# Feed-forward quantisation stage: integer products as int32 on GpSimd, with the surrounding quantising steps redistributed between ScalarE and VectorE

A Trainium2 kernel in raw Bass, reviewed for correctness before it was run.

## The reference

~~~python
import numpy as np
import jax
import jax.numpy as jnp
def _softmax(x, axis=-1):
    return jax.nn.softmax(x, axis=axis)
def _gelu(x):
    return jax.nn.gelu(x, approximate=True)
def _silu(x):
    return jax.nn.silu(x)
def _sigmoid(x):
    return jax.nn.sigmoid(x)
def _layernorm(x, axis=-1, eps=1e-05):
    m = jnp.mean(x, axis=axis, keepdims=True)
    v = jnp.var(x, axis=axis, keepdims=True)
    return (x - m) / jnp.sqrt(v + eps)
def _scatter_add(tgt, idx, src, axis=0):
    return tgt.at[idx].add(src)
def _segment_sum(src, seg, n):
    return jax.ops.segment_sum(src, seg, n)
kernel_name = 'mk_decoder_postln_d1_seqx_r4_e13aba'
def setup_inputs(seed: int=0):
    np.random.seed(seed)
    _w = jnp.asarray
    def _rec_inputs():
        import jax
        import jax.numpy as jnp
        _rk = jax.random.key(seed)
        x = -0.0002928 + 1 * jax.random.normal(jax.random.fold_in(_rk, 1), (32, 112, 256), jnp.float32)
        _lenS = 112 - jax.random.randint(jax.random.fold_in(_rk, 7), (32,), 0, max(1, 112 // 4) + 1, jnp.int32)
        _lenS2 = 375 - jax.random.randint(jax.random.fold_in(_rk, 8), (32,), 0, max(1, 375 // 4) + 1, jnp.int32)
        _ctx_1024P = jax.random.normal(jax.random.fold_in(_rk, 11), (32, 16, 256), jnp.float32)
        _ctx_1024c = jax.random.dirichlet(jax.random.fold_in(_rk, 511), 0.3 * jnp.ones((16,), jnp.float32), (32, 375))
        _ctx_1024t = jnp.einsum('bsk,bkd->bsd', _ctx_1024c, _ctx_1024P)
        _ctx_1024t = _ctx_1024t * jax.lax.rsqrt(jnp.mean(jnp.square(_ctx_1024t)) + 1e-12) * 0.953939
        ctx_1024 = -1.39393e-06 + 0.999914 * (_ctx_1024t + 0.3 * jax.random.normal(jax.random.fold_in(_rk, 611), (32, 375, 256), jnp.float32))
        return (x, ctx_1024)
    x, ctx_1024 = _rec_inputs()
    def _L0_attn_setup():
        import jax, jax.numpy as jnp
        import numpy as np
        D_MODEL = 256
        N_HEADS = 16
        HEAD_DIM = D_MODEL // N_HEADS
        BATCH = 2
        SEQ = 512
        def _alibi_bias(seq_len, n_heads, dtype):
            slopes = 1.0 / 2.0 ** (jnp.arange(n_heads, dtype=dtype) / n_heads)
            rel = jnp.arange(seq_len, dtype=dtype)[None, :] - jnp.arange(seq_len, dtype=dtype)[:, None]
            return slopes[:, None, None] * rel[None, :, :]
        key = jax.random.key(seed)
        ks = jax.random.split(key, 9)
        s = 0.02
        return {'x': jax.random.normal(ks[0], (BATCH, SEQ, D_MODEL), dtype=jnp.float32), 'Wq': jax.random.normal(ks[1], (D_MODEL, D_MODEL), dtype=jnp.float32) * s, 'bq': jnp.zeros((D_MODEL,), dtype=jnp.float32), 'Wk': jax.random.normal(ks[2], (D_MODEL, D_MODEL), dtype=jnp.float32) * s, 'bk': jnp.zeros((D_MODEL,), dtype=jnp.float32), 'Wv': jax.random.normal(ks[3], (D_MODEL, D_MODEL), dtype=jnp.float32) * s, 'bv': jnp.zeros((D_MODEL,), dtype=jnp.float32), 'Wo': jax.random.normal(ks[4], (D_MODEL, D_MODEL), dtype=jnp.float32) * s, 'bo': jnpp_zeros() if False else jnp.zeros((D_MODEL,), dtype=jnp.float32)}
    _L0_attn_all = _L0_attn_setup()
    _L0_attn_in = {k: v for k, v in _L0_attn_all.items() if k in ('Wq', 'bq', 'Wk', 'bk', 'Wv', 'bv', 'Wo', 'bo')}
    del _L0_attn_all
    def _L0_xattn_setup():
        import jax, jax.numpy as jnp
        import numpy as np
        import math
        D_MODEL = 256
        N_HEADS = 16
        D_HEAD = D_MODEL // N_HEADS
        key = jax.random.key(seed)
        ks = jax.random.split(key, 11)
        N, L, S = (2, 512, 512)
        inp = {'queries': jax.random.normal(ks[0], (N, L, D_MODEL), dtype=jnp.float32), 'keys': jax.random.normal(ks[1], (N, S, D_MODEL), dtype=jnp.float32), 'values': jax.random.normal(ks[2], (N, S, D_MODEL), dtype=jnp.float32), 'Wq': jax.random.normal(ks[3], (D_MODEL, N_HEADS * D_HEAD), dtype=jnp.float32) / math.sqrt(D_MODEL), 'bq': jnp.zeros((N_HEADS * D_HEAD,), dtype=jnp.float32), 'Wk': jax.random.normal(ks[4], (D_MODEL, N_HEADS * D_HEAD), dtype=jnp.float32) / math.sqrt(D_MODEL), 'bk': jnp.zeros((N_HEADS * D_HEAD,), dtype=jnp.float32), 'Wv': jax.random.normal(ks[5], (D_MODEL, N_HEADS * D_HEAD), dtype=jnp.float32) / math.sqrt(D_MODEL), 'bv': jnp.zeros((N_HEADS * D_HEAD,), dtype=jnp.float32), 'Wo': jax.random.normal(ks[6], (N_HEADS * D_HEAD, D_MODEL), dtype=jnp.float32) / math.sqrt(N_HEADS * D_HEAD), 'bo': jnp.zeros((D_MODEL,), dtype=jnp.float32)}
        return inp
    _L0_xattn_all = _L0_xattn_setup()
    _L0_xattn_in = {k: v for k, v in _L0_xattn_all.items() if k in ('Wq', 'bq', 'Wk', 'bk', 'Wv', 'bv', 'Wo', 'bo')}
    del _L0_xattn_all
    def _L0_ffn_setup():
        import jax, jax.numpy as jnp
        import numpy as np
        BLOCK = 32
        W_BITS = 4
        ACT_BITS = 16
        def act_qdq(x):
            qmax = 2.0 ** (ACT_BITS - 1) - 1.0
            scale = jnp.maximum(jnp.max(jnp.abs(x)) / qmax, 1e-12)
            return jnp.clip(jnp.round(x / scale), -qmax - 1.0, qmax) * scale
        def fixed_qdq_u16(x):
            scale = 1.0 / 65536.0
            return jnp.clip(jnp.round(x / scale), 0.0, 65535.0) * scale
        def lpbq_dequant(w):
            O, I = w.shape
            qmax = 2.0 ** (W_BITS - 1) - 1.0
            wb = w.reshape(O, I // BLOCK, BLOCK)
            s = jnp.maximum(jnp.max(jnp.abs(wb), axis=-1, keepdims=True) / qmax, 1e-12)
            wq = jnp.clip(jnp.round(wb / s), -qmax - 1.0, qmax) * s
            return wq.reshape(O, I)
        key = jax.random.key(seed)
        k1, k2, k3, k4 = jax.random.split(key, 4)
        B, S, H, I = (2, 1024, 256, 768)
        x = jax.random.normal(k1, (B, S, H), jnp.float32)
        w_gate = jax.random.normal(k2, (I, H), jnp.float32) * 0.02
        w_up = jax.random.normal(k3, (I, H), jnp.float32) * 0.02
        w_down = jax.random.normal(k4, (H, I), jnp.float32) * 0.02
        return {'x': x, 'w_gate': w_gate, 'w_up': w_up, 'w_down': w_down}
    _L0_ffn_all = _L0_ffn_setup()
    _L0_ffn_in = {k: v for k, v in _L0_ffn_all.items() if k in ('w_gate', 'w_up', 'w_down')}
    del _L0_ffn_all
    return {'x': x, 'ctx_1024': ctx_1024, 'L0_attn_Wq': _L0_attn_in['Wq'], 'L0_attn_bq': _L0_attn_in['bq'], 'L0_attn_Wk': _L0_attn_in['Wk'], 'L0_attn_bk': _L0_attn_in['bk'], 'L0_attn_Wv': _L0_attn_in['Wv'], 'L0_attn_bv': _L0_attn_in['bv'], 'L0_attn_Wo': _L0_attn_in['Wo'], 'L0_attn_bo': _L0_attn_in['bo'], 'L0_xattn_Wq': _L0_xattn_in['Wq'], 'L0_xattn_bq': _L0_xattn_in['bq'], 'L0_xattn_Wk': _L0_xattn_in['Wk'], 'L0_xattn_bk': _L0_xattn_in['bk'], 'L0_xattn_Wv': _L0_xattn_in['Wv'], 'L0_xattn_bv': _L0_xattn_in['bv'], 'L0_xattn_Wo': _L0_xattn_in['Wo'], 'L0_xattn_bo': _L0_xattn_in['bo'], 'L0_ffn_w_gate': _L0_ffn_in['w_gate'], 'L0_ffn_w_up': _L0_ffn_in['w_up'], 'L0_ffn_w_down': _L0_ffn_in['w_down']}
def reference(x, ctx_1024, L0_attn_Wq, L0_attn_bq, L0_attn_Wk, L0_attn_bk, L0_attn_Wv, L0_attn_bv, L0_attn_Wo, L0_attn_bo, L0_xattn_Wq, L0_xattn_bq, L0_xattn_Wk, L0_xattn_bk, L0_xattn_Wv, L0_xattn_bv, L0_xattn_Wo, L0_xattn_bo, L0_ffn_w_gate, L0_ffn_w_up, L0_ffn_w_down):
    import jax
    import jax.numpy as jnp
    def _L0_attn_ref(x, Wq, bq, Wk, bk, Wv, bv, Wo, bo):
        import jax, jax.numpy as jnp
        import numpy as np
        D_MODEL = 256
        N_HEADS = 16
        HEAD_DIM = D_MODEL // N_HEADS
        BATCH = 2
        SEQ = 512
        def _alibi_bias(seq_len, n_heads, dtype):
            slopes = 1.0 / 2.0 ** (jnp.arange(n_heads, dtype=dtype) / n_heads)
            rel = jnp.arange(seq_len, dtype=dtype)[None, :] - jnp.arange(seq_len, dtype=dtype)[:, None]
            return slopes[:, None, None] * rel[None, :, :]
        B, S, D = x.shape
        H, Hd = (N_HEADS, HEAD_DIM)
        scale = Hd ** (-0.5)
        Q = (x @ Wq + bq).reshape(B, S, H, Hd)
        K = (x @ Wk + bk).reshape(B, S, H, Hd)
        V = (x @ Wv + bv).reshape(B, S, H, Hd)
        scores = jnp.einsum('bqhd,bkhd->bhqk', Q, K) * scale
        scores = scores + _alibi_bias(S, H, x.dtype)[None]
        attn = jax.nn.softmax(scores, axis=-1)
        out = jnp.einsum('bhqk,bkhd->bqhd', attn, V).reshape(B, S, D)
        return out @ Wo + bo
    def _L0_xattn_ref(queries, keys, values, Wq, bq, Wk, bk, Wv, bv, Wo, bo):
        import jax, jax.numpy as jnp
        import numpy as np
        import math
        D_MODEL = 256
        N_HEADS = 16
        D_HEAD = D_MODEL // N_HEADS
        N, L, _ = queries.shape
        S = keys.shape[1]
        H, D = (N_HEADS, D_HEAD)
        q = (queries @ Wq + bq).reshape(N, L, H, D)
        k = (keys @ Wk + bk).reshape(N, S, H, D)
        v = (values @ Wv + bv).reshape(N, S, H, D)
        sm = jnp.einsum('nlhd,nshd->nlhs', q, k) / math.sqrt(D)
        sm = jax.nn.softmax(sm, axis=1)
        attn = jnp.einsum('nlhs,nshd->nlhd', sm, v).reshape(N, L, H * D)
        return attn @ Wo + bo
    def _L0_ffn_ref(x, w_gate, w_up, w_down):
        import jax, jax.numpy as jnp
        import numpy as np
        BLOCK = 32
        W_BITS = 4
        ACT_BITS = 16
        def act_qdq(x):
            qmax = 2.0 ** (ACT_BITS - 1) - 1.0
            scale = jnp.maximum(jnp.max(jnp.abs(x)) / qmax, 1e-12)
            return jnp.clip(jnp.round(x / scale), -qmax - 1.0, qmax) * scale
        def fixed_qdq_u16(x):
            scale = 1.0 / 65536.0
            return jnp.clip(jnp.round(x / scale), 0.0, 65535.0) * scale
        def lpbq_dequant(w):
            O, I = w.shape
            qmax = 2.0 ** (W_BITS - 1) - 1.0
            wb = w.reshape(O, I // BLOCK, BLOCK)
            s = jnp.maximum(jnp.max(jnp.abs(wb), axis=-1, keepdims=True) / qmax, 1e-12)
            wq = jnp.clip(jnp.round(wb / s), -qmax - 1.0, qmax) * s
            return wq.reshape(O, I)
        x = act_qdq(x)
        up = act_qdq(x @ lpbq_dequant(w_up).T)
        gate = act_qdq(x @ lpbq_dequant(w_gate).T)
        sig = fixed_qdq_u16(jax.nn.sigmoid(gate))
        gate = act_qdq(gate * sig)
        o = act_qdq(gate * up)
        return o @ lpbq_dequant(w_down).T
    x = _layernorm(x + _L0_attn_ref(x, L0_attn_Wq, L0_attn_bq, L0_attn_Wk, L0_attn_bk, L0_attn_Wv, L0_attn_bv, L0_attn_Wo, L0_attn_bo), axis=-1)
    x = _layernorm(x + _L0_xattn_ref(x, ctx_1024, ctx_1024, L0_xattn_Wq, L0_xattn_bq, L0_xattn_Wk, L0_xattn_bk, L0_xattn_Wv, L0_xattn_bv, L0_xattn_Wo, L0_xattn_bo), axis=-1)
    x = _layernorm(x + _L0_ffn_ref(x, L0_ffn_w_gate, L0_ffn_w_up, L0_ffn_w_down), axis=-1)
    return x
_drawn_inputs = setup_inputs
def setup_inputs(seed=0):
    import zlib
    import numpy as np
    out = dict(_drawn_inputs(seed))
    spreads = {'L0_attn_bq': (0.0, 2.0),
     'L0_attn_bk': (0.0, 2.0),
     'L0_attn_bv': (0.0, 0.548),
     'L0_attn_bo': (0.0, 0.1),
     'L0_xattn_bq': (0.0, 2.0),
     'L0_xattn_bk': (0.0, 0.1),
     'L0_xattn_bv': (0.0, 0.1),
     'L0_xattn_bo': (0.0, 0.1)}
    factors = {'L0_attn_Wq': 8.0, 'L0_attn_Wk': 8.0}
    for name, (base, spread) in spreads.items():
        noise = np.random.default_rng([zlib.crc32(name.encode()), seed]).standard_normal(out[name].shape)
        drawn = base * np.exp(spread * noise) if base else spread * noise
        out[name] = jnp.asarray(drawn.astype(out[name].dtype))
    for name, factor in factors.items():
        out[name] = (out[name] * factor).astype(out[name].dtype)
    return out
~~~

## The kernel before

This version passed the check below.

Parts that the change does not touch are left out, as marked.

~~~python
from contextlib import ExitStack
import numpy as np
import concourse.bass as bass
from concourse import mybir
F32 = mybir.dt.float32
F32R = mybir.dt.float32r
BF16 = mybir.dt.bfloat16
I16 = mybir.dt.int16
U16 = mybir.dt.uint16
ALU = mybir.AluOpType
ACT = mybir.ActivationFunctionType
AX = mybir.AxisListType
B, L, S, D = 32, 112, 375, 256
H, HD = 16, 16
P = 128
KT = D // P
OCT, QUAD = 8, 4
NC = 3
C = S // NC
SP = S + 1
NU = KT * NC
BY_HEAD = (1, 4)
SHIFTED = tuple(u for u in range(NU) if u not in BY_HEAD)
NSH = len(SHIFTED)
NBH = len(BY_HEAD)
QW = QUAD * L
HALF_ROWS = QUAD * HD
BANK = 512
SCALE = HD ** -0.5
EPS = 1e-5
F = 768
FT = F // P
GT = 4 * L
NG = B * L // GT
QBLK = 32
QMAX = 2.0 ** 15 - 1.0
WMAX = 2.0 ** 3 - 1.0
TINY = 1e-12
SIGQ = 65536.0
LOW = 15
HIGH = -16
STAGES = 7
FIRST = 1 - STAGES
LOOP_FROM = 2
LOOP_PAIRS = (B - STAGES - LOOP_FROM) // 2
LOOP_TO = LOOP_FROM + 2 * LOOP_PAIRS
WORK_USES = (
    (("x2T", 1), ("K0", 4), ("V0", 4), ("Vs", 5), ("PT1", 5), ("Ks", 6), ("Qx", 4), ("K1", 4), ("PT2", 5), ("AVs0", 5)),
    (("AVs1", 4), ("Os", 4), ("Ox", 2), ("V1", 4), ("PT0", 5), ("xT", 6), ("x1T", 4), ("Qs", 6), ("V2", 4), ("ctxT0", 5),
     ("PT3", 5), ("ctxT1", 5)),
)
SLOT_USES = (
# ... lines 53 to 55 left out
WORK_OF = {use: bank for bank, uses in enumerate(WORK_USES) for use, _ in uses}
SLOT_OF = {unit: slot for slot, uses in enumerate(SLOT_USES) for unit, _ in uses}
# ... lines 58 to 104 left out
def decoder(nc, a, out, x2_dram):
    with ExitStack() as persist:
        def keep(name, shape, dt=F32):
            return persist.enter_context(nc.sbuf_tensor(name, shape, dt))
# ... lines 109 to 118 left out
class AttentionConstants:
    def __init__(self, ctx, nc, a, x2T_all):
        def sb(name, shape, dt=F32):
            return ctx.enter_context(nc.sbuf_tensor(name, shape, dt))
        self.a = a
        self.const_ld = ctx.enter_context(nc.semaphore("const_ld"))
        self.cleared = ctx.enter_context(nc.semaphore("alibi_cleared"))
# ... lines 126 to 142 left out
        N_CONST = len(names) + len(columns) + len(rows) + 8
# ... lines 144 to 175 left out
def quantise_weights(nc, a, ident, wT, w_down, constants):
    NB = KT * F // QBLK
    with ExitStack() as ctx:
        def sb(name, shape, dt=F32):
            return ctx.enter_context(nc.sbuf_tensor(name, shape, dt))
        def sem(name):
            return ctx.enter_context(nc.semaphore(name))
# ... lines 183 to 189 left out
        bank = [ctx.enter_context(nc.psum_tensor(f"wbank{p}", [P, BANK], F32)) for p in range(2)]
        HALF = F // 2
        N_FILLS = 2 * KT
# ... lines 193 to 204 left out
        def _(dve):
# ... lines 206 to 211 left out
            for e, n in enumerate(load_order):
# ... lines 213 to 215 left out
                dve.wait_ge(step_done, 4 * e + 1)
                dve.tensor_scalar(scale[n][:], scale[n][:], 1.0 / WMAX, TINY, ALU.mult, ALU.max).then_inc(step_done, 1)
                dve.wait_ge(step_done, 4 * e + 2)
                dve.reciprocal(inverse[n][:], scale[n][:]).then_inc(step_done, 1)
                dve.wait_ge(step_done, 4 * e + 3)
                dve.tensor_tensor(quant[n][:], raw[n][:],
                                  inverse[n][:].rearrange("p (b o) -> p b o", o=1).broadcast_to([P, NB, QBLK]),
                                  ALU.mult).then_inc(step_done, 1)
                dve.wait_ge(step_done, 4 * e + 4)
                dst = value[n][:] if n in value else w_down[:].rearrange("p t (b e) -> p (t b) e", e=QBLK)
                dve.tensor_tensor(dst, quant[n][:],
                                  scale[n][:].rearrange("p (b o) -> p b o", o=1).broadcast_to([P, NB, QBLK]),
                                  ALU.mult).then_inc(value_done, 1)
                if n == "w_down":
                    for f in range(N_FILLS):
# ... lines 231 to 259 left out
def attention(nc, a, ident, x2T_all, xmax_all, x2_dram, constants):
    with ExitStack() as ctx:
        def sb(name, shape, dt=F32):
            return ctx.enter_context(nc.sbuf_tensor(name, shape, dt))
        def sem(name):
            return ctx.enter_context(nc.semaphore(name))
# ... lines 266 to 312 left out
        score = [ctx.enter_context(nc.psum_tensor(f"score{p}", [P, 2, BANK], F32)) for p in range(2)]
        work = [ctx.enter_context(nc.psum_tensor(f"work{p}", [P, BANK], F32)) for p in range(2)]
        outX = ctx.enter_context(nc.psum_tensor("outX", [P, KT, 2 * L], F32))
        maxT = ctx.enter_context(nc.psum_tensor("maxT", [P, BANK], F32))
# ... lines 317 to 352 left out
        def wait_fill(eng, *uses):
            for bank, (n, use) in latest_of_banks(uses):
                eng.wait_ge(filled[bank], n.fills(use) + 1)
        def wait_drain(eng, *uses):
            for bank, (n, use) in latest_of_banks(uses):
                eng.wait_ge(drained[bank], n.fills(use) + 1)
        block = ctx.enter_context(nc.Block())
        @block.sync
# ... lines 361 to 440 left out
        def _(act):
            act.wait_ge(const_ld, constants.LOADED)
            act.activation(warm[:, 0:1], mask8[:, 0:1], ACT.Exp)
            for n in ("xWk", "xWv"):
                act.activation(split[n][0][:], w[n], ACT.Copy).then_inc(consts, 1)
            act.activation(sel[:], sel_raw, ACT.Copy).then_inc(consts, 1)
            def exp_self(n, t):
                act.wait_ge(nmax_s_done, n.times(KT, t + 1))
# ... lines 449 to 471 left out
            def copy_max(n, u):
                i = SHIFTED.index(u)
                act.wait_ge(nmaxT_done, n.shifts(i + 1))
                wait(act, shifted, n.shifts(i - 1))
                act.activation(nmaxT[(n.par * NSH + i) % 2][:, 0:C], maxT[:, 0:C], ACT.Copy).then_inc(nmaxT_copied, 1)
            def hi_with_bias(n, use, dst, bias, done):
                wait_fill(act, (n, use))
# ... lines 479 to 491 left out
            def drain_copy(n, use, dst, rows_, cols, readers):
                b = WORK_OF[use]
                wait_fill(act, (n, use), *((n.back(1), r) for r in readers))
                act.activation(dst, work[b][0:rows_, 0:cols], ACT.Copy).then_inc(drained[b], 1)
            def copy_xT(n):
                drain_copy(n, "xT", xT[:].rearrange("p k l -> p (k l)"), P, KT * L, ("Ks", "Qs", "Vs"))
# ... lines 498 to 510 left out
            def even_self(n, t):
# ... lines 512 to 514 left out
                act.activation(evenT[:, t, :], work[WORK_OF[use]][:, 0:L], ACT.Copy,
                               scale=even_odd[:, 0:1]).then_inc(even_s, 1)
            def even_cross(n):
                act.wait_ge(av_done, n.times(NU, NU))
                wait(act, oxT_done, n.back(1).times(1, 1))
                act.activation(evenX[:], outX[:, :, 0:L], ACT.Copy, scale=even_odd[:, 0:1]).then_inc(even_x, 1)
            def hi_context(n, k):
                use = f"ctxT{k}"
                last = [(n.back(1), u) for u in ("K1", "V2")] if k == 0 else []
                wait_fill(act, (n, use), *last)
                act.activation(ctxT[0][:, k, 0:S], work[WORK_OF[use]][:, 0:S], ACT.Copy).then_inc(ctx_hi, 1)
            def hi_keys_cross(n, m):
                use = f"K{m}"
# ... lines 528 to 591 left out
        def _(dve):
            dve.wait_ge(const_ld, constants.LOADED)
            for n in ("aWq", "xWq"):
                dve.tensor_scalar(w[n][:], w[n][:], SCALE, None, ALU.mult).then_inc(consts, 1)
            for n in ("abq", "xbq"):
                dve.tensor_scalar(bcol[n][:], bcol[n][:], SCALE, None, ALU.mult).then_inc(consts, 1)
            dve.wait_ge(consts, 13)
            for n in ("xWk", "xWv"):
# ... lines 600 to 606 left out
            def sum_cross(n, u):
                p = u % 2
                dve.wait_ge(exp_c, n.times(NU, u + 1))
                dve.tensor_reduce(Zc[p][:], Px[p][:], AX.X, ALU.add).then_inc(z_c, 1)
            def reciprocal_cross(n, u):
                if u in BY_HEAD:
# ... lines 613 to 625 left out
            def max_cross(n, u):
# ... lines 627 to 635 left out
                dve.tensor_reduce(dst,
                                  score[SLOT_OF[f"C{u}"]][0:C, :, 0:QW].rearrange("s q (h l) -> s q h l", h=QUAD),
                                  AX.X, ALU.max, negate=True).then_inc(done, 1)
            def max_self(n, t):
                dve.wait_ge(scores_s, n.times(KT, t + 1))
                wait(dve, exp_s, n.back(1).times(KT, t + 1))
                dve.tensor_reduce(nmax_s[:, OCT * t:OCT * (t + 1)].rearrange("s (q h) -> s q h", q=2),
                                  score[SLOT_OF[f"S{t}"]][0:L, :, 0:QW].rearrange("s q (h l) -> s q h l", h=QUAD),
                                  AX.X, ALU.max, negate=True).then_inc(nmax_s_done, 1)
            def lo_with_bias(n, use, dst, hi, bias, hi_sem):
                b = WORK_OF[use]
# ... lines 647 to 678 left out
            def pick_self(n, t):
                dve.wait_ge(even_s, n.times(KT, t + 1))
                dve.scalar_tensor_tensor(sumT[:, t, :], work[WORK_OF[f"AVs{t}"]][:, L:2 * L], even_odd[:, 1:2],
                                         evenT[:, t, :], ALU.mult, ALU.add).then_inc(sum_s, 1)
            def divide_self(n, t):
                b = WORK_OF[f"AVs{t}"]
# ... lines 685 to 688 left out
            def pick_cross(n):
                dve.wait_ge(even_x, n.times(1, 1))
                wait_fill(dve, (n.back(1), "Ox"))
                dve.scalar_tensor_tensor(OxT[:], outX[:, :, L:2 * L], even_odd[:, 1:2], evenX[:],
                                         ALU.mult, ALU.add).then_inc(oxT_done, 1)
            def residual(n, k):
                use, sum_, add = (("Os", r1, xb), ("Ox", r2, x1b[n.par]))[k]
# ... lines 696 to 706 left out
            def add_eps(n, k):
                dve.wait_ge(mv_done[k], n.times(1, 1))
                dve.tensor_scalar(vare[k][:], mv[k][:, 1:2], EPS, None, ALU.add).then_inc(var_done[k], 1)
            def norm_self(n):
                dve.wait_ge(rstd_done[0], n.times(1, 1))
# ... lines 712 to 825 left out
        def _(pe):
# ... lines 827 to 832 left out
            def fill(n, use, *sources):
                bank = WORK_OF[use]
                wait_drain(pe, *((n, s) for s in sources if WORK_OF[s] != bank))
                wait(pe, drained[bank], n.fills(use))
                return work[bank]
            def wait_slot(n, unit):
                last, batch = next(before(SLOT_USES[SLOT_OF[unit]], unit, n.off), (None, None))
                if last is not None:
                    old = Batch(n.pair, batch)
                    kind, u = last[0], int(last[1:])
                    wait(pe, *((exp_s, old.times(KT, u + 1)) if kind == "S" else (exp_c, old.times(NU, u + 1))))
            def three(dst, lhs, rhs, first, last):
                pe.matmul(dst, lhs[0], rhs[0], start=first, stop=False)
                pe.matmul(dst, lhs[0], rhs[1], start=False, stop=False)
                return pe.matmul(dst, lhs[1], rhs[0], start=False, stop=last)
            def row_halves(dst, lhs, rhs, t, cols, first):
                for i, (a, b) in enumerate(((0, 0), (0, 1), (1, 0))):
                    for q in range(2):
# ... lines 851 to 1045 left out
def feed_forward(nc, out, x2_dram, ident, x2T_all, xmax_all, wT, w_down):
    with ExitStack() as keep:
        def sb(name, shape, dt=F32):
            return keep.enter_context(nc.sbuf_tensor(name, shape, dt))
        U = sb("U", [P, NG, FT, GT])
# ... lines 1051 to 1056 left out
        with ExitStack() as parts:
            xh = [[parts.enter_context(nc.sbuf_tensor(f"xq{q}_{p}", [P, KT, GT], F32R)) for p in ("hi", "lo")]
# ... lines 1059 to 1061 left out
class GlobalMax:
    def __init__(self, ctx, nc, name, ones, ident, bank):
        self.ones, self.ident, self.bank = ones, ident, bank
        self.diag = ctx.enter_context(nc.sbuf_tensor(f"{name}_diag", [P, P], F32))
        self.col = ctx.enter_context(nc.sbuf_tensor(f"{name}_col", [P, 1], F32))
        self.top = ctx.enter_context(nc.sbuf_tensor(f"{name}_top", [P, 1], F32))
        self.col_done = ctx.enter_context(nc.semaphore(f"{name}_col_done"))
        self.diag_done = ctx.enter_context(nc.semaphore(f"{name}_diag_done"))
        self.spread = ctx.enter_context(nc.semaphore(f"{name}_spread"))
        self.top_done = ctx.enter_context(nc.semaphore(f"{name}_top_done"))
    def vector(self, dve, maxima):
        self.spread_out(dve, maxima)
        self.gather(dve)
    def spread_out(self, dve, maxima):
        dve.tensor_reduce(self.col[:], maxima, AX.X, ALU.max).then_inc(self.col_done, 1)
        dve.wait_ge(self.col_done, 1)
        dve.tensor_scalar(self.diag[:], self.ident[:], self.col[:, 0:1], None, ALU.mult).then_inc(self.diag_done, 1)
    def gather(self, dve):
        dve.wait_ge(self.spread, 1)
        dve.tensor_reduce(self.top[:], self.bank, AX.X, ALU.max).then_inc(self.top_done, 1)
        dve.wait_ge(self.top_done, 1)
    def tensor(self, pe):
        pe.wait_ge(self.diag_done, 1)
        pe.matmul(self.bank, self.ones[:], self.diag[:], start=True, stop=True).then_inc(self.spread, 1)
HG = FT // 2
NH = 2 * NG
def xpart(x2T_all, g, part_):
    return x2T_all[:].bitcast(I16)[:, :, bass.ds(g * (2 * GT) + part_ * GT, GT)]
def half_of(t, g, h):
    return t[:, bass.ds(g, 1), h * HG:(h + 1) * HG, :].rearrange("p o m t -> p (o m) t")
def over_groups(eng, step):
    for g in range(2):
        step(g, g, False)
# ... lines 1095 to 1099 left out
class Steps:
    def __init__(self, dve, sem):
        self.dve, self.sem, self.count = dve, sem, 0
    def done(self, ins):
        self.count += 1
        ins.then_inc(self.sem, 1)
        self.dve.wait_ge(self.sem, self.count)
    def quantiser(self, top, unit, scale, inv):
        self.done(self.dve.tensor_scalar(scale[:], top[:], unit[:, 0:1], None, ALU.mult))
        self.done(self.dve.tensor_scalar(scale[:], scale[:], 1.0 / QMAX, TINY, ALU.mult, ALU.max))
        self.done(self.dve.reciprocal(inv[:], scale[:]))
        self.done(self.dve.tensor_scalar(inv[:], inv[:], unit[:, 0:1], None, ALU.mult))
def gate_and_up(nc, x2T_all, xmax_all, w_gate, w_up, w_down, wd, ident, ones, U, up_q, xh, tiny):
    GATE, UP, HIDDEN = 0, 1, 2
    N = HG * GT
    N_FILLS = 2 * KT
    with ExitStack() as ctx:
        def sb(name, shape, dt=F32):
            return ctx.enter_context(nc.sbuf_tensor(name, shape, dt))
        def sem(name):
            return ctx.enter_context(nc.semaphore(name))
        xq = sb("xq", [P, KT, GT], I16)
        warm = sb("g_warm", [P, 1])
        maxima = {n: sb(f"{n}_maxima", [P, NH]) for n in ("gate", "up", "glu", "h")}
        room = up_q[:].rearrange("p g m t -> p (g m t)")
        sig = [room[:, 2 * k * N:2 * (k + 1) * N].bitcast(F32).rearrange("p (m t) -> p m t", m=HG) for k in range(2)]
        gate_q = [room[:, (4 + k) * N:(5 + k) * N].rearrange("p (m t) -> p m t", m=HG) for k in range(2)]
        sig_q = [room[:, (6 + k) * N:(7 + k) * N].bitcast(U16).rearrange("p (m t) -> p m t", m=HG) for k in range(2)]
        ints = w_down[:].rearrange("p k n -> p (k n)").bitcast(I16)
        glu_q = [ints[:, h * N:(h + 1) * N].rearrange("p (m t) -> p m t", m=HG) for h in range(2)]
        bank = [ctx.enter_context(nc.psum_tensor(f"gbank{h}", [P, HG, BANK], F32)) for h in range(2)]
        spare = [ctx.enter_context(nc.psum_tensor(f"gspare{p}", [P, BANK], F32)) for p in range(2)]
        ones_done, steps, xq_done, xpart_done = (sem(f"g{n}") for n in ("ones_done", "steps", "xq_done", "xpart_done"))
        x_parts, up_parts_done, product = sem("x_parts"), sem("up_parts_done"), sem("product")
        gate_stored, gate_maxed, gate_ready = sem("gate_stored"), sem("gate_maxed"), sem("gate_ready")
        turned, hi_done, lo_done = sem("d_turned"), sem("d_hi_done"), sem("d_lo_done")
        up_maxed, up_ready, scales_ready = sem("up_maxed"), sem("up_ready"), sem("scales_ready")
        gate_q_done, sig_done, sig_q_done = sem("gate_q_done"), sem("sig_done"), sem("sig_q_done")
        glu_done, glu_maxed = sem("glu_done"), sem("glu_maxed")
        glu_q_done, up_q_done, h_done, h_maxed = sem("glu_q_done"), sem("up_q_done"), sem("h_done"), sem("h_maxed")
        TURN = HG * P
        places = {"x": spare[1][:, TURN:TURN + P], "gate": spare[1][:, TURN:TURN + P], "up": spare[1][:, TURN:TURN + P],
                  "glu": spare[0][:, TURN:TURN + P], "h": spare[1][:, TURN:TURN + P]}
        top = {n: GlobalMax(ctx, nc, f"{n}_top", ones, ident, place) for n, place in places.items()}
        block = ctx.enter_context(nc.Block())
        def down_part(half, f):
            return wd[half][:, (f % 2) * HG:(f % 2 + 1) * HG, (f // 2) * P:(f // 2 + 1) * P]
        def turned_rows(f):
            return spare[f % 2][:, 0:TURN].rearrange("p (m n) -> p m n", m=HG)
        @block.gpsimd
        def _(pool):
            pool.memset(ones[:], 1.0).then_inc(ones_done, 1)
            def up_parts(g, p):
                pool.wait_ge(product, g * 2 + (NH - 2))
                pool.tensor_copy(xh[p][0][:], xpart(x2T_all, g, 0))
                pool.tensor_copy(xh[p][1][:], xpart(x2T_all, g, 1)).then_inc(up_parts_done, 1)
            def up_step(g, p, last):
                if not last:
                    up_parts(g + 1, 1 - p)
            over_groups(pool, up_step)
        @block.scalar
        def _(act):
            def parts(stage, g, p):
                wait(act, product, g * 2 + (stage * NH - 2))
                act.activation(xh[p][0][:], xpart(x2T_all, g, 0), ACT.Copy)
                act.activation(xh[p][1][:], xpart(x2T_all, g, 1), ACT.Copy).then_inc(x_parts, 1)
            def store_gate(g, h):
                act.wait_ge(product, g * 2 + (h + 1))
                act.activation(half_of(U, g, h), bank[h][:, :, 0:GT], ACT.Copy).then_inc(gate_stored, 1)
            def gate_step(g, p, last):
                store_gate(g, 0)
                if last:
                    parts(UP, 0, 0)
                else:
                    act.wait_ge(xpart_done, g + 2)
                    parts(GATE, g + 1, 1 - p)
                store_gate(g, 1)
            def down_high(f):
                act.wait_ge(turned, f + 1)
                act.activation(down_part(0, f), turned_rows(f), ACT.Copy).then_inc(hi_done, 1)
            def sigmoid(g, h):
                wait(act, glu_done, g * 2 + (h - 1))
                act.activation(gate_q[h], half_of(U, g, h), ACT.Copy, scale=tiny["gate_inv"][:, 0:1])\
                    .then_inc(gate_q_done, 1)
                act.wait_ge(gate_q_done, g * 2 + (h + 1))
                act.activation(sig[h], gate_q[h], ACT.Sigmoid, scale=tiny["gate_scale"][:, 0:1]).then_inc(sig_done, 1)
                act.wait_ge(sig_done, g * 2 + (h + 1))
                act.activation(sig_q[h], sig[h], ACT.Copy, scale=SIGQ).then_inc(sig_q_done, 1)
            def up_step(g, p, last):
                sigmoid(g, 0)
                if isinstance(g, int) and g == 0:
                    down_high(2)
                    down_high(3)
                if last:
                    parts(HIDDEN, 0, 0)
                sigmoid(g, 1)
            def glu_integers(g, h):
                wait(act, h_done, g * 2 + (h - 1))
                act.activation(glu_q[h], half_of(U, g, h), ACT.Copy, scale=tiny["glu_inv"][:, 0:1])\
                    .then_inc(glu_q_done, 1)
            def up_integers(g, h):
                act.wait_ge(product, g * 2 + (HIDDEN * NH + h + 1))
                act.activation(half_of(up_q, g, h), bank[h][:, :, 0:GT], ACT.Copy, scale=tiny["up_inv"][:, 0:1])\
                    .then_inc(up_q_done, 1)
            def hidden_step(g, p, last):
                first = isinstance(g, int) and g == 0
                up_integers(g, 0)
                if first:
                    up_integers(g, 1)
                    act.wait_ge(scales_ready, 1)
                glu_integers(g, 0)
                if not last:
                    parts(HIDDEN, g + 1, 1 - p)
                if not first:
                    up_integers(g, 1)
                glu_integers(g, 1)
            act.wait_ge(xpart_done, 1)
            parts(GATE, 0, 0)
            over_groups(act, gate_step)
            down_high(0)
            down_high(1)
            act.activation(warm[:], ident[:, 0:1], ACT.Sigmoid)
            act.wait_ge(gate_ready, 1)
            over_groups(act, up_step)
            act.wait_ge(up_ready, 1)
            over_groups(act, hidden_step)
        @block.vector
        def _(dve):
            def quantise_x(g):
                wait(dve, xpart_done, g)
                dve.tensor_scalar(xq[:], x2T_all[:, :, bass.ds(g * GT, GT)], tiny["x_inv"][:, 0:1], None,
                                  ALU.mult).then_inc(xq_done, 1)
                dve.wait_ge(xq_done, g + 1)
                dve.tensor_scalar(xpart(x2T_all, g, 0), xq[:], HIGH, None, ALU.bitwise_and)
                dve.tensor_scalar(xpart(x2T_all, g, 1), xq[:], LOW, None, ALU.bitwise_and).then_inc(xpart_done, 1)
            def largest_of_U(n, stored, maxed, g, h):
                dve.wait_ge(stored, g * 2 + (h + 1))
                dve.tensor_reduce(maxima[n][:, bass.ds(g * 2 + h, 1)], half_of(U, g, h), AX.XY, ALU.max,
                                  apply_absolute_value=True).then_inc(maxed, 1)
            def largest_gate(g, h):
                largest_of_U("gate", gate_stored, gate_maxed, g, h)
            def gate_step(g, p, last):
                if not isinstance(g, int) or g > 0:
                    largest_gate(g - 1, 1)
                if not last:
                    quantise_x(g + 1)
                largest_gate(g, 0)
            def down_low(f):
                dve.wait_ge(hi_done, f + 1)
                dve.tensor_tensor(down_part(1, f), turned_rows(f), down_part(0, f).bitcast(F32), ALU.subtract)\
                    .then_inc(lo_done, 1)
            def largest_up(g, h):
                dve.wait_ge(product, g * 2 + (UP * NH + h + 1))
                dve.tensor_reduce(maxima["up"][:, bass.ds(g * 2 + h, 1)], bank[h][:, :, 0:GT], AX.XY, ALU.max,
                                  apply_absolute_value=True).then_inc(up_maxed, 1)
            def glu(g, h):
                dve.wait_ge(sig_q_done, g * 2 + (h + 1))
                dve.tensor_tensor(half_of(U, g, h), gate_q[h], sig_q[h], ALU.mult).then_inc(glu_done, 1)
            def largest_glu(g, h):
                largest_of_U("glu", glu_done, glu_maxed, g, h)
            def up_step(g, p, last):
                largest_up(g, 0)
                glu(g, 0)
                if isinstance(g, int) and g == 0:
                    down_low(2)
                    down_low(3)
                else:
                    largest_glu(g - 1, 1)
                largest_up(g, 1)
                if last:
                    dve.wait_ge(up_maxed, NH)
                    top["up"].spread_out(dve, maxima["up"][:])
                    largest_glu(g, 0)
                    top["up"].gather(dve)
                    small.quantiser(top["up"].top, tiny["x_scale"], tiny["up_scale"], tiny["up_inv"])
                    dve.tensor_copy(tiny["up_unit"][:], tiny["up_scale"][:]).then_inc(up_ready, 1)
                    glu(g, 1)
                else:
                    glu(g, 1)
                    largest_glu(g, 0)
            def hidden(g, h):
                dve.wait_ge(glu_q_done, g * 2 + (h + 1))
                dve.wait_ge(up_q_done, g * 2 + (h + 1))
                dve.tensor_tensor(half_of(U, g, h), glu_q[h], half_of(up_q, g, h), ALU.mult).then_inc(h_done, 1)
            def largest_hidden(g, h):
                largest_of_U("h", h_done, h_maxed, g, h)
            def hidden_step(g, p, last):
                hidden(g, 0)
                if not isinstance(g, int) or g > 0:
                    largest_hidden(g - 1, 1)
                if last:
                    largest_hidden(g, 0)
                    hidden(g, 1)
                else:
                    hidden(g, 1)
                    largest_hidden(g, 0)
            top["x"].vector(dve, xmax_all[:])
            small = Steps(dve, steps)
            small.done(dve.tensor_scalar(tiny["x_scale"][:], top["x"].top[:], 1.0 / QMAX, TINY, ALU.mult, ALU.max))
            small.done(dve.reciprocal(tiny["x_inv"][:], tiny["x_scale"][:]))
            quantise_x(0)
            over_groups(dve, gate_step)
            largest_gate(NG - 1, 1)
            dve.wait_ge(gate_maxed, NH)
            top["gate"].spread_out(dve, maxima["gate"][:])
            down_low(0)
            down_low(1)
            top["gate"].gather(dve)
            small.quantiser(top["gate"].top, tiny["x_scale"], tiny["gate_scale"], tiny["gate_inv"])
            dve.tensor_scalar(tiny["glu_unit"][:], tiny["gate_scale"][:], 1.0 / SIGQ, None, ALU.mult)\
                .then_inc(gate_ready, 1)
            over_groups(dve, up_step)
            largest_glu(NG - 1, 1)
            dve.wait_ge(glu_maxed, NH)
            top["glu"].spread_out(dve, maxima["glu"][:])
            top["glu"].gather(dve)
            dve.wait_ge(gate_ready, 1)
            dve.wait_ge(up_ready, 1)
            small.quantiser(top["glu"].top, tiny["glu_unit"], tiny["glu_scale"], tiny["glu_inv"])
            dve.tensor_scalar(tiny["h_unit"][:], tiny["glu_scale"][:], tiny["up_unit"][:, 0:1], None, ALU.mult)\
                .then_inc(scales_ready, 1)
            over_groups(dve, hidden_step)
            largest_hidden(NG - 1, 1)
            dve.wait_ge(h_maxed, NH)
            top["h"].vector(dve, maxima["h"][:])
            small.quantiser(top["h"].top, tiny["h_unit"], tiny["h_scale"], tiny["h_inv"])
        @block.tensor
        def _(pe):
            def products(stage, w, g, p, h, freed, freed_before):
                if stage == UP and not (isinstance(g, int) and g == 0):
                    pe.wait_ge(up_parts_done, g)
                else:
                    pe.wait_ge(x_parts, g + {GATE: 1, UP: NG + 1, HIDDEN: NG + 2}[stage])
                if isinstance(g, int) and g == 0:
                    if freed_before is not None:
                        pe.wait_ge(freed_before, NH - 1 + h)
                else:
                    pe.wait_ge(freed, g * 2 + (h - 1))
                for m in range(h * HG, (h + 1) * HG):
                    for k in range(KT):
                        lhs = [x[:, k, m * P:(m + 1) * P] for x in w]
                        rhs = [x[:, k, :] for x in xh[p]]
                        dst = bank[h][:, m % HG, 0:GT]
                        pe.matmul(dst, lhs[0], rhs[0], start=(k == 0), stop=False)
                        pe.matmul(dst, lhs[0], rhs[1], start=False, stop=False)
                        ins = pe.matmul(dst, lhs[1], rhs[0], start=False, stop=(k == KT - 1))
                ins.then_inc(product, 1)
            def turn_down(f):
                if f >= 2:
                    pe.wait_ge(lo_done, f - 1)
                for j in range(HG):
                    m = (f % 2) * HG + j
                    ins = pe.transpose(spare[f % 2][:, j * P:(j + 1) * P], w_down[:, f // 2, m * P:(m + 1) * P], ident[:])
                ins.then_inc(turned, 1)
            def gate_step(g, p, last):
                for h in range(2):
                    products(GATE, w_gate, g, p, h, gate_stored, None)
            def up_step(g, p, last):
                products(UP, w_up, g, p, 0, up_maxed, gate_stored)
                if isinstance(g, int) and g == 0:
                    pe.wait_ge(lo_done, 2)
                    top["gate"].tensor(pe)
                    turn_down(2)
                    pe.wait_ge(top["gate"].top_done, 1)
                    turn_down(3)
                products(UP, w_up, g, p, 1, up_maxed, gate_stored)
            def hidden_step(g, p, last):
                products(HIDDEN, w_up, g, p, 0, up_q_done, up_maxed)
                if isinstance(g, int) and g == 0:
# ... lines 1369 to 1380 left out
def down(nc, out, x2_dram, x2T_all, w_up, wd, U, up_q, tiny):
    TG = GT // L
    PAIR = 2 * L
    with ExitStack() as ctx:
        def sb(name, shape, dt=F32):
            return ctx.enter_context(nc.sbuf_tensor(name, shape, dt))
        def sem(name):
            return ctx.enter_context(nc.semaphore(name))
# ... lines 1389 to 1404 left out
        obank = [ctx.enter_context(nc.psum_tensor(f"obank{p}", [P, BANK], F32)) for p in range(4)]
# ... lines 1406 to 1413 left out
        def _(sp):
            def load(n, par):
                sp.dma_start(x2[par], x2_dram[bass.ds(n, 1)].rearrange("o l d -> (o l) d")).then_inc(x2_ld[par], 16)
            def store(n, par, count):
                sp.wait_ge(res_done, count)
                sp.dma_start(out[bass.ds(n, 1)].rearrange("o l d -> (o l) d"), res[par]).then_inc(out_st[par], 16)
            for t in range(TG):
                load(t, t)
# ... lines 1422 to 1431 left out
        def _(pool):
            pool.memset(half[:], -0.5).then_inc(half_done, 1)
            pool.wait_ge(half_done, 1)
            def root(count, p):
                pool.wait_ge(fvar_done, count)
                pool.tensor_tensor(rstd[p][:], vare[p][:], half[:], ALU.pow).then_inc(frstd_done, 1)
            with pool.Fori(0, NG) as g:
                for t in range(TG):
                    root(g * TG + (t + 1), t % 2)
        @block.scalar
        def _(act):
            def ints(g, q):
                wait(act, split_done, g * 2 + (q - 1))
                act.activation(hq[q], U[:, bass.ds(g, 1), :, q * PAIR:(q + 1) * PAIR].rearrange("p o m t -> p (o m) t"),
                               ACT.Copy, scale=tiny["h_inv"][:, 0:1]).then_inc(ints_done, 1)
            def floats(g, q):
                act.wait_ge(split_done, g * 2 + (q + 1))
                wait(act, down_done, g * TG + (2 * q - 2))
                act.activation(hh[q][0], hq_high[q], ACT.Copy)
                act.activation(hh[q][1], hq_low[q], ACT.Copy).then_inc(floats_done, 1)
            ints(0, 0)
            ints(0, 1)
            floats(0, 0)
            ints(1, 0)
            floats(0, 1)
            ints(1, 1)
            floats(1, 0)
            with act.Fori(1, NG - 1) as g:
                ints(g + 1, 0)
                floats(g, 1)
                ints(g + 1, 1)
                floats(g + 1, 0)
            floats(NG - 1, 1)
        @block.vector
        def _(dve):
            def split(g, q):
                dve.wait_ge(ints_done, g * 2 + (q + 1))
                wait(dve, floats_done, g * 2 + (q - 1))
                dve.tensor_scalar(hq_high[q], hq[q], HIGH, None, ALU.bitwise_and)
                dve.tensor_scalar(hq_low[q], hq[q], LOW, None, ALU.bitwise_and).then_inc(split_done, 1)
            def residual(count, loads, t):
                p = t % 2
# ... lines 1474 to 1476 left out
                dve.scalar_tensor_tensor(r[p], obank[t][0:L, 0:D], tiny["h_scale"][:, 0:1][0:L], x2[t],
                                         ALU.mult, ALU.add).then_inc(resid_done, 1)
                dve.wait_ge(resid_done, count)
                dve.bn_stats(stats[p][:], r[p]).then_inc(fbn_done, 1)
# ... lines 1481 to 1483 left out
                dve.wait_ge(fmv_done, count)
                dve.tensor_scalar(vare[p][:], mv[p][:, 1:2], EPS, None, ALU.add).then_inc(fvar_done, 1)
            def norm(count, p, stored):
                dve.wait_ge(frstd_done, count)
                wait(dve, out_st[p], stored)
                dve.tensor_scalar(res[p], r[p], mv[p][:, 0:1], rstd[p][:, 0:1], ALU.subtract, ALU.mult)\
                    .then_inc(res_done, 1)
# ... lines 1491 to 1528 left out
_INS = {"x": "x", "ctx_1024": "ctx",
# ... lines 1530 to 1555 left out
def kernel(**inputs):
# ... lines 1557 to 1562 left out
    for short, v in given.items():
        arrays[f"in_{short}"] = v
        aps[short] = nc.dram_tensor(f"in_{short}", v.shape, mybir.dt.from_np(v.dtype), kind="ExternalInput").ap()
    out = nc.dram_tensor("out_0", (B, L, D), F32, kind="ExternalOutput").ap()
    x2_dram = nc.dram_tensor("x2_scratch", (B, L, D), F32, kind="Internal").ap()
# ... lines 1568 to 1571 left out
~~~

## The change

The two elementwise products of the quantised feed-forward part (gate integers times sigmoid integers, then their requantised result times the up integers) move from VectorE to GpSimd as int32 multiplications. Their results are stored in place in `U`, viewed as int32. VectorE takes over the sigmoid integers and the glu integers, and ScalarE takes back the splitting of the UP inputs, which GpSimd did before. All int32 scratch lives in `up_q`, and the up integers become a two-slot buffer instead of a full array, so the work is spread over four engines.

~~~diff
--- before.py
+++ after.py
@@ -5,8 +5,9 @@
 F32 = mybir.dt.float32
 F32R = mybir.dt.float32r
 BF16 = mybir.dt.bfloat16
 I16 = mybir.dt.int16
+I32 = mybir.dt.int32
 U16 = mybir.dt.uint16
 ALU = mybir.AluOpType
 ACT = mybir.ActivationFunctionType
 AX = mybir.AxisListType
@@ -36,8 +37,9 @@
 QMAX = 2.0 ** 15 - 1.0
 WMAX = 2.0 ** 3 - 1.0
 TINY = 1e-12
 SIGQ = 65536.0
+SIGQ_MAX = 65535.0
 LOW = 15
 HIGH = -16
 STAGES = 7
 FIRST = 1 - STAGES
@@ -1120,18 +1122,21 @@
             return ctx.enter_context(nc.semaphore(name))
         xq = sb("xq", [P, KT, GT], I16)
         warm = sb("g_warm", [P, 1])
         maxima = {n: sb(f"{n}_maxima", [P, NH]) for n in ("gate", "up", "glu", "h")}
-        room = up_q[:].rearrange("p g m t -> p (g m t)")
-        sig = [room[:, 2 * k * N:2 * (k + 1) * N].bitcast(F32).rearrange("p (m t) -> p m t", m=HG) for k in range(2)]
-        gate_q = [room[:, (4 + k) * N:(5 + k) * N].rearrange("p (m t) -> p m t", m=HG) for k in range(2)]
-        sig_q = [room[:, (6 + k) * N:(7 + k) * N].bitcast(U16).rearrange("p (m t) -> p m t", m=HG) for k in range(2)]
-        ints = w_down[:].rearrange("p k n -> p (k n)").bitcast(I16)
-        glu_q = [ints[:, h * N:(h + 1) * N].rearrange("p (m t) -> p m t", m=HG) for h in range(2)]
+        room = up_q[:].rearrange("p g m t -> p (g m t)").bitcast(I32)
+        def tile_of_room(k):
+            return room[:, k * N:(k + 1) * N].rearrange("p (m t) -> p m t", m=HG)
+        sig = [tile_of_room(h).bitcast(F32) for h in range(2)]
+        gate_q = [tile_of_room(2 + h) for h in range(2)]
+        sig_q = [tile_of_room(4 + h) for h in range(2)]
+        glu_q = [tile_of_room(h) for h in range(2)]
+        up_int = [tile_of_room(6 + h) for h in range(2)]
+        products_of_U = U[:].bitcast(I32)
         bank = [ctx.enter_context(nc.psum_tensor(f"gbank{h}", [P, HG, BANK], F32)) for h in range(2)]
         spare = [ctx.enter_context(nc.psum_tensor(f"gspare{p}", [P, BANK], F32)) for p in range(2)]
         ones_done, steps, xq_done, xpart_done = (sem(f"g{n}") for n in ("ones_done", "steps", "xq_done", "xpart_done"))
-        x_parts, up_parts_done, product = sem("x_parts"), sem("up_parts_done"), sem("product")
+        x_parts, product = sem("x_parts"), sem("product")
         gate_stored, gate_maxed, gate_ready = sem("gate_stored"), sem("gate_maxed"), sem("gate_ready")
         turned, hi_done, lo_done = sem("d_turned"), sem("d_hi_done"), sem("d_lo_done")
         up_maxed, up_ready, scales_ready = sem("up_maxed"), sem("up_ready"), sem("scales_ready")
         gate_q_done, sig_done, sig_q_done = sem("gate_q_done"), sem("sig_done"), sem("sig_q_done")
@@ -1148,16 +1153,23 @@
             return spare[f % 2][:, 0:TURN].rearrange("p (m n) -> p m n", m=HG)
         @block.gpsimd
         def _(pool):
             pool.memset(ones[:], 1.0).then_inc(ones_done, 1)
-            def up_parts(g, p):
-                pool.wait_ge(product, g * 2 + (NH - 2))
-                pool.tensor_copy(xh[p][0][:], xpart(x2T_all, g, 0))
-                pool.tensor_copy(xh[p][1][:], xpart(x2T_all, g, 1)).then_inc(up_parts_done, 1)
+            def glu(g, h):
+                pool.wait_ge(sig_q_done, g * 2 + (h + 1))
+                pool.tensor_tensor(half_of(products_of_U, g, h), gate_q[h], sig_q[h], ALU.mult).then_inc(glu_done, 1)
             def up_step(g, p, last):
-                if not last:
-                    up_parts(g + 1, 1 - p)
+                glu(g, 0)
+                glu(g, 1)
+            def hidden(g, h):
+                pool.wait_ge(glu_q_done, g * 2 + (h + 1))
+                pool.wait_ge(up_q_done, g * 2 + (h + 1))
+                pool.tensor_tensor(half_of(products_of_U, g, h), glu_q[h], up_int[h], ALU.mult).then_inc(h_done, 1)
+            def hidden_step(g, p, last):
+                hidden(g, 0)
+                hidden(g, 1)
             over_groups(pool, up_step)
+            over_groups(pool, hidden_step)
         @block.scalar
         def _(act):
             def parts(stage, g, p):
                 wait(act, product, g * 2 + (stage * NH - 2))
@@ -1182,38 +1194,28 @@
                 act.activation(gate_q[h], half_of(U, g, h), ACT.Copy, scale=tiny["gate_inv"][:, 0:1])\
                     .then_inc(gate_q_done, 1)
                 act.wait_ge(gate_q_done, g * 2 + (h + 1))
                 act.activation(sig[h], gate_q[h], ACT.Sigmoid, scale=tiny["gate_scale"][:, 0:1]).then_inc(sig_done, 1)
-                act.wait_ge(sig_done, g * 2 + (h + 1))
-                act.activation(sig_q[h], sig[h], ACT.Copy, scale=SIGQ).then_inc(sig_q_done, 1)
             def up_step(g, p, last):
                 sigmoid(g, 0)
                 if isinstance(g, int) and g == 0:
                     down_high(2)
                     down_high(3)
                 if last:
                     parts(HIDDEN, 0, 0)
+                else:
+                    parts(UP, g + 1, 1 - p)
                 sigmoid(g, 1)
-            def glu_integers(g, h):
-                wait(act, h_done, g * 2 + (h - 1))
-                act.activation(glu_q[h], half_of(U, g, h), ACT.Copy, scale=tiny["glu_inv"][:, 0:1])\
-                    .then_inc(glu_q_done, 1)
             def up_integers(g, h):
                 act.wait_ge(product, g * 2 + (HIDDEN * NH + h + 1))
-                act.activation(half_of(up_q, g, h), bank[h][:, :, 0:GT], ACT.Copy, scale=tiny["up_inv"][:, 0:1])\
+                wait(act, h_done, g * 2 + (h - 1))
+                act.activation(up_int[h], bank[h][:, :, 0:GT], ACT.Copy, scale=tiny["up_inv"][:, 0:1])\
                     .then_inc(up_q_done, 1)
             def hidden_step(g, p, last):
-                first = isinstance(g, int) and g == 0
                 up_integers(g, 0)
-                if first:
-                    up_integers(g, 1)
-                    act.wait_ge(scales_ready, 1)
-                glu_integers(g, 0)
                 if not last:
                     parts(HIDDEN, g + 1, 1 - p)
-                if not first:
-                    up_integers(g, 1)
-                glu_integers(g, 1)
+                up_integers(g, 1)
             act.wait_ge(xpart_done, 1)
             parts(GATE, 0, 0)
             over_groups(act, gate_step)
             down_high(0)
@@ -1231,14 +1233,14 @@
                                   ALU.mult).then_inc(xq_done, 1)
                 dve.wait_ge(xq_done, g + 1)
                 dve.tensor_scalar(xpart(x2T_all, g, 0), xq[:], HIGH, None, ALU.bitwise_and)
                 dve.tensor_scalar(xpart(x2T_all, g, 1), xq[:], LOW, None, ALU.bitwise_and).then_inc(xpart_done, 1)
-            def largest_of_U(n, stored, maxed, g, h):
+            def largest_of(n, values, stored, maxed, g, h):
                 dve.wait_ge(stored, g * 2 + (h + 1))
-                dve.tensor_reduce(maxima[n][:, bass.ds(g * 2 + h, 1)], half_of(U, g, h), AX.XY, ALU.max,
+                dve.tensor_reduce(maxima[n][:, bass.ds(g * 2 + h, 1)], half_of(values, g, h), AX.XY, ALU.max,
                                   apply_absolute_value=True).then_inc(maxed, 1)
             def largest_gate(g, h):
-                largest_of_U("gate", gate_stored, gate_maxed, g, h)
+                largest_of("gate", U, gate_stored, gate_maxed, g, h)
             def gate_step(g, p, last):
                 if not isinstance(g, int) or g > 0:
                     largest_gate(g - 1, 1)
                 if not last:
@@ -1251,49 +1253,45 @@
             def largest_up(g, h):
                 dve.wait_ge(product, g * 2 + (UP * NH + h + 1))
                 dve.tensor_reduce(maxima["up"][:, bass.ds(g * 2 + h, 1)], bank[h][:, :, 0:GT], AX.XY, ALU.max,
                                   apply_absolute_value=True).then_inc(up_maxed, 1)
-            def glu(g, h):
-                dve.wait_ge(sig_q_done, g * 2 + (h + 1))
-                dve.tensor_tensor(half_of(U, g, h), gate_q[h], sig_q[h], ALU.mult).then_inc(glu_done, 1)
+            def sigmoid_integers(g, h):
+                dve.wait_ge(sig_done, g * 2 + (h + 1))
+                wait(dve, glu_done, g * 2 + (h - 1))
+                dve.tensor_scalar(sig_q[h], sig[h], SIGQ, SIGQ_MAX, ALU.mult, ALU.min).then_inc(sig_q_done, 1)
             def largest_glu(g, h):
-                largest_of_U("glu", glu_done, glu_maxed, g, h)
+                largest_of("glu", products_of_U, glu_done, glu_maxed, g, h)
             def up_step(g, p, last):
                 largest_up(g, 0)
-                glu(g, 0)
+                sigmoid_integers(g, 0)
                 if isinstance(g, int) and g == 0:
                     down_low(2)
                     down_low(3)
                 else:
                     largest_glu(g - 1, 1)
                 largest_up(g, 1)
+                sigmoid_integers(g, 1)
                 if last:
                     dve.wait_ge(up_maxed, NH)
                     top["up"].spread_out(dve, maxima["up"][:])
                     largest_glu(g, 0)
                     top["up"].gather(dve)
                     small.quantiser(top["up"].top, tiny["x_scale"], tiny["up_scale"], tiny["up_inv"])
                     dve.tensor_copy(tiny["up_unit"][:], tiny["up_scale"][:]).then_inc(up_ready, 1)
-                    glu(g, 1)
                 else:
-                    glu(g, 1)
                     largest_glu(g, 0)
-            def hidden(g, h):
-                dve.wait_ge(glu_q_done, g * 2 + (h + 1))
-                dve.wait_ge(up_q_done, g * 2 + (h + 1))
-                dve.tensor_tensor(half_of(U, g, h), glu_q[h], half_of(up_q, g, h), ALU.mult).then_inc(h_done, 1)
+            def glu_integers(g, h):
+                wait(dve, h_done, g * 2 + (h - 1))
+                dve.tensor_scalar(glu_q[h], half_of(products_of_U, g, h), tiny["glu_inv"][:, 0:1], None, ALU.mult)\
+                    .then_inc(glu_q_done, 1)
             def largest_hidden(g, h):
-                largest_of_U("h", h_done, h_maxed, g, h)
+                largest_of("h", products_of_U, h_done, h_maxed, g, h)
             def hidden_step(g, p, last):
-                hidden(g, 0)
+                glu_integers(g, 0)
                 if not isinstance(g, int) or g > 0:
                     largest_hidden(g - 1, 1)
-                if last:
-                    largest_hidden(g, 0)
-                    hidden(g, 1)
-                else:
-                    hidden(g, 1)
-                    largest_hidden(g, 0)
+                glu_integers(g, 1)
+                largest_hidden(g, 0)
             top["x"].vector(dve, xmax_all[:])
             small = Steps(dve, steps)
             small.done(dve.tensor_scalar(tiny["x_scale"][:], top["x"].top[:], 1.0 / QMAX, TINY, ALU.mult, ALU.max))
             small.done(dve.reciprocal(tiny["x_inv"][:], tiny["x_scale"][:]))
@@ -1325,12 +1323,9 @@
             small.quantiser(top["h"].top, tiny["h_unit"], tiny["h_scale"], tiny["h_inv"])
         @block.tensor
         def _(pe):
             def products(stage, w, g, p, h, freed, freed_before):
-                if stage == UP and not (isinstance(g, int) and g == 0):
-                    pe.wait_ge(up_parts_done, g)
-                else:
-                    pe.wait_ge(x_parts, g + {GATE: 1, UP: NG + 1, HIDDEN: NG + 2}[stage])
+                pe.wait_ge(x_parts, g + (stage * NG + 1))
                 if isinstance(g, int) and g == 0:
                     if freed_before is not None:
                         pe.wait_ge(freed_before, NH - 1 + h)
                 else:
@@ -1441,9 +1436,9 @@
         @block.scalar
         def _(act):
             def ints(g, q):
                 wait(act, split_done, g * 2 + (q - 1))
-                act.activation(hq[q], U[:, bass.ds(g, 1), :, q * PAIR:(q + 1) * PAIR].rearrange("p o m t -> p (o m) t"),
+                act.activation(hq[q], U[:].bitcast(I32)[:, bass.ds(g, 1), :, q * PAIR:(q + 1) * PAIR].rearrange("p o m t -> p (o m) t"),
                                ACT.Copy, scale=tiny["h_inv"][:, 0:1]).then_inc(ints_done, 1)
             def floats(g, q):
                 act.wait_ge(split_done, g * 2 + (q + 1))
                 wait(act, down_done, g * TG + (2 * q - 2))
~~~

## The check

The check is the build for the chip, then a run in the instruction-level simulator with its race detector on. The run must end, and the outputs must be finite and agree with the reference within bounds. The ways it can end:

A. it passes
B. a data race: two accesses to the same memory (SBUF, PSUM or DRAM) that nothing orders, a PSUM bank conflict among them
C. a semaphore race: a wait that different increments can meet, or an increment or clear that is not ordered with a wait and can change what the wait sees
D. deadlock or hang: instructions wait on each other for ever, whether the build finds the cycle, the simulator stops, or the run times out
E. NaN or inf turns up in an output or on the way
F. wrong values: finite, but they differ from the reference by more than the check allows
G. a read of memory that was never written or still holds another tile's data, or an access out of bounds
H. the build refuses the kernel: no space, an operand or instruction that the hardware rules do not allow, or a check of the builder such as low-precision accumulation
I. the chip stops the program with an error

## The review, before the run

**Scratch layout.** `NG` is 8, `N` is 3·448 = 1344, and `up_q` has 8·6·448 = 21504 int16 elements per partition. That is 10752 int32 words, or exactly eight tiles of `N`. `sig` takes tiles 0–1, `gate_q` 2–3, `sig_q` 4–5 and `up_int` 6–7. `glu_q` reuses tiles 0–1. Its first write follows the glu maximum, which needs all 16 `glu_done`, and that in turn implies every read of `sig` has ended.

**`x_parts`.** ScalarE now gives 8 increments per stage. GATE is 1+7, UP is one in the last `gate_step` plus 7 in `up_step`, and HIDDEN is 1+7. `pe.wait_ge(x_parts, g + (stage * NG + 1))` therefore asks 1–8, 9–16 and 17–24, which matches.

`parts(UP, g + 1, 1 - p)` waits for `product` at 2(g+1)+14 = 2g+16. That is the end of UP group g−1, the last user of `xh[1-p]`. For g=0 it is 16, the end of all gate products. `parts(HIDDEN, 0, 0)` waits for 30, the end of UP group 6.

**Up stage.**
- `gate_q[h]` and `sig[h]` are rewritten after `wait(act, glu_done, g * 2 + (h - 1))`, the count after `glu(g-1, h)`. GpSimd waited for `sig_q_done` first, so VectorE's read of `sig[h]` is also covered.
- `sig_q[h]` is rewritten under the same count on VectorE.
- GpSimd overwrites `U` at (g, h) only after `sig_q_done`, which follows `sig_done`, which follows ScalarE's read of that half of `U`.
- `largest_glu` waits for `glu_done` at 2g+h+1. There are 1+7·2+1 = 16 of them, which meets `glu_maxed` at `NH`.

**Hidden stage.** GpSimd needs both `glu_q_done` and `up_q_done` at 2g+h+1. Both producers wait for `h_done` at 2g+h−1, so each two-slot buffer is free when it is refilled. `U` is overwritten after `glu_integers` has read it. `h_maxed` reaches 16. Each of these semaphores has a single incrementing engine.

**Dropped `scales_ready` wait.** This was the only visible wait on the increment of the VectorE write of `h_unit`, which VectorE reads later. `dve.wait_ge(h_maxed, NH)` lies between, and its increments come from later VectorE instructions. The kernel already relies on in-order completion within an engine: `xpart_done` is raised only by the second of two writes. `glu_inv` passes through `Steps.done`, which waits. `up_inv` still has `act.wait_ge(up_ready, 1)`. Increments that nobody waits for already existed (`lo_done` reaches 4, highest wait 2).

**Deadlock.** At UP group 0, ScalarE runs `sigmoid(0,0)`, `down_high(2)`, `down_high(3)`, `parts(UP,1,1)`. The tensor engine reaches `turn_down(3)` without needing `parts(UP,1,1)`. In the last UP group, `sigmoid_integers(7,1)` needs only `sig_done` 16 and `glu_done` 14. `largest_glu(7,0)` needs `glu_done` 15, which GpSimd can give. The hidden group-0 maximum waits for no ScalarE step beyond the UP stage, so no cycle appears.

**PSUM.** GpSimd touches no PSUM. ScalarE reads `bank[h]` after `product`, and the tensor engine rewrites it after `up_q_done`.

**Numerics.** The largest first product is 32767·65535 = 2147385345, below 2^31. Rounded to fp32 it is 2147385344, still in range. The second is about 1.07e9. `SIGQ_MAX` replaces the saturation that uint16 gave. Reading int32 through fp32 rounds at 24 bits, as the earlier fp32 product did. `down` now reads `U` through `bitcast(I32)`, so integer bits are not read as floats there.

**Least trust.** The int32 operand forms are new: `pool.tensor_tensor(..., ALU.mult)` on int32, `tensor_reduce` with `apply_absolute_value` from int32 to fp32, and fp32-to-int32 rounding on ScalarE and VectorE. The Trainium skill's GPSIMD Engine Reference states native exact integer arithmetic only for add and says the ordinary elementwise path is fp32. The range argument holds for either kind of multiplication. The int16 stores already relied on the same kind of conversion. Some left-out lines of `down` and of the tensor program cannot be read, but the change leaves them alone.

Chances: A 86%, B 3%, C 1%, D 2%, E 1%, F 3%, G 1%, H 3%, I 0%.

Forecast: A.

## The result

The version passed the check. It also gave the right result on a Trainium2 chip.

## Why

The version passed the check and gave the right result on a Trainium2 chip. No run with a part left out is shown, so each slip below is reasoned from the code and not run.

**The two-slot `up_int`.** The up integers used to fill the whole of `up_q`. They now live in two tiles that every group reuses. ScalarE writes a tile and GpSimd reads it in `hidden`, so the new line `wait(act, h_done, g * 2 + (h - 1))` in `up_integers` is needed. Before the write for (g, h), the count 2g+h−1 says that `hidden(g-1, h)` has ended. Without the line, ScalarE would wait only for `product`. That chain goes back through the tensor engine to `up_q_done`, which says that ScalarE left the bank and says nothing about GpSimd's read. The outcome would be a race.

**The first product.** `sigmoid` keeps `wait(act, glu_done, g * 2 + (h - 1))`, though `glu_done` now comes from GpSimd. The count still means that `glu(g-1, h)` has read `gate_q[h]`. Since GpSimd first waited for `sig_q_done`, VectorE has also read `sig[h]`. The VectorE wait for `glu_done` in `sigmoid_integers` follows from `sig_done` already, so it is a second guard.

**`U` in place.** At (g, h), `glu` overwrites values that ScalarE and VectorE have read. ScalarE's read is ordered through `gate_q_done`, `sig_done` and `sig_q_done`. VectorE's `largest_gate` reads are ordered by `dve.wait_ge(gate_maxed, NH)` and `gate_ready`. The second overwrite, in `hidden`, follows the reads of `largest_glu` through `dve.wait_ge(glu_maxed, NH)`, and that of `glu_integers` through `glu_q_done`.

**Shared scratch.** `up_q` holds 10752 int32 words per partition, eight tiles of 1344. `glu_q` takes the tiles of `sig`. Its first write comes after all 16 `glu_done`, and so after the last read of `sig`.

**`x_parts`.** ScalarE gives eight increments in each of three stages, and the tensor engine waits for `g + (stage * NG + 1)`, that is 1 to 24. Without the new `parts(UP, g + 1, 1 - p)`, the count would stop at 9 while the tensor engine waited for 10. The next increment, from `parts(HIDDEN, 0, 0)`, itself waits for `product` at 30, so the run would hang.

**Numbers.** The first product is at most 32767·65535 = 2147385345 in size, below 2^31. The second is at most about 1.07e9. `SIGQ_MAX` keeps the reference's clip at 65535. Without it the product 32767·65536 = 2147418112 would still fit in int32, so the clamp is there for agreement with the reference and not against overflow.

**The reader in `down`.** `ints` views `U` through `bitcast(I32)`. Without the bitcast, integers from −8388607 to −1 would be fp32 NaN patterns, −8388608 would be −inf, and the rest, zero apart, would be unrelated floats.

**Not settled.** The passing runs do not tell whether GpSimd multiplies int32 natively or through fp32. They do not show how each fp32-to-int32 conversion rounds either, only that the results stay within bounds. The helper `wait` is not printed; `over_groups` and the hidden-stage lines of the tensor program are only partly readable.

## On a chip

A simulator pass alone leaves open how the chip's GpSimd multiplies int32 and how the engines round on conversion; the GPSIMD page of the Trainium skill states native exact arithmetic only for add. Here the run on the chip gave the right result, so for these inputs neither spoils the output, though how the chip does it stays unknown.

## The review in hindsight

The forecast was right. The step that decided it was counting every two-slot buffer against its new reader: "Both producers wait for `h_done` at 2g+h−1, so each two-slot buffer is free when it is refilled." That covers the one buffer that shrank, `up_int`, whose guard is a new line. The `x_parts` count of 1 to 24 closed the other structural change, and the bound 2147385345 closed the question of range for either kind of multiplication.

There is a real gap. For the in-place writes to `U`, the review named only the nearest reader: ScalarE in the up stage and `glu_integers` in the hidden stage. VectorE's `largest_gate` and `largest_glu` read the same bytes before GpSimd overwrites them. `dve.wait_ge(gate_maxed, NH)` with `gate_ready`, and `dve.wait_ge(glu_maxed, NH)`, order those reads, so the conclusion stands, but that part of the argument was incomplete. The line "The hidden group-0 maximum waits for no ScalarE step beyond the UP stage" does not hold if it means `largest_hidden(0, 0)`, which waits through `h_done` for ScalarE's `up_integers(0, 0)`; that step waits for `product` and `up_ready` and for no hidden-stage maximum, so the printed lines still show no cycle.

The doubt about int32 operand forms was fairly placed: the review's visible code could not settle it, and the build and both runs showed that the forms are accepted and the results right.

## What to carry to other kernels

When a step moves to another engine, recount each semaphore that it raised or waited for, and ask whether the count still covers every reader of the buffer, the reductions included. When a full array becomes a two-slot buffer, look for a new wait by the writer on the last reader's semaphore; a chain through another engine may show only that the writer itself has finished. When floats become integers in place, bound the largest product against the dtype and check that every later reader uses the new view.
